# A change to a kernel

A Trainium2 kernel in raw Bass. Each change is traced through the code before it is run; then its result is given, and at the end why.

## The inputs

From the reference program:

~~~python
kernel_name = 'mk_prb_d1_jaxref_r4_5d60d1'
~~~

The reference program's inputs, by name, type and shape:

~~~text
L0_attn_x: float32 [2, 4096, 512]
L0_attn_W_to_kv: float32 [128, 512]
L0_attn_W_compress: float32 [64, 128]
L0_attn_ln_gamma: float32 [64]
L0_attn_ln_beta: float32 [64]
L0_attn_W_q_comp: float32 [64, 64]
L0_attn_W_kv_comp: float32 [128, 64]
L0_attn_W_comp2lat: float32 [128, 64]
L0_attn_W_out_res: float32 [512, 128]
L0_attn_b_out_res: float32 [512]
L0_ffn_router_w: float32 [16, 512]
L0_ffn_gate_w: float32 [16, 512, 256]
L0_ffn_up_w: float32 [16, 512, 256]
L0_ffn_down_w: float32 [16, 256, 512]
L0_ffn_shared_gate_w: float32 [512, 512]
L0_ffn_shared_up_w: float32 [512, 512]
L0_ffn_shared_down_w: float32 [512, 512]
~~~

## The kernel

This version passes the check below. Parts that the changes do not touch are left out, as marked.

~~~python
from contextlib import ExitStack
import math
import numpy as np
import concourse.bass as bass
from concourse import mybir
F32 = mybir.dt.float32
F32R = mybir.dt.float32r
BF16 = mybir.dt.bfloat16
I32 = mybir.dt.int32
ALU = mybir.AluOpType
ACT = mybir.ActivationFunctionType
AX = mybir.AxisListType
P = 128
B, T, D = 2, 4096, 512
N = B * T
E, FE, FS = 16, 256, 512
C = 64
LAT = 128
GT = 4
GROUP = GT * P
NG = N // GROUP
KD = D // P
FC = FS // P
RT = P
AHEAD = 4
NRT = 2 * N // RT + E
TILES = NRT - 1
REGION = 2 * N
LIST = E * REGION + RT
# ... lines 30 to 32 left out
NEG = -1.0e30
# ... lines 34 to 36 left out
def value(ap):
    return ap.bitcast(F32)
# ... lines 39 to 43 left out
def after(eng, sem, value):
    if isinstance(value, int) and value <= 0:
        return
    eng.wait_ge(sem, value)
# ... lines 48 to 76 stand in the diff
        ps = lambda name: ctx.enter_context(nc.psum_tensor(name, [P, 512], F32))
        sem = lambda name: ctx.enter_context(nc.semaphore(name))
# ... lines 79 to 84 left out
        tri = sb("tri", [P, 2, P]); before = sb("before", [P, P], BF16); ones = sb("ones", [P, P], BF16)
        rt = sb("rt", [P, 5, E])
        upto = sb("upto", [P, E, E])
        powers = sb("powers", [P, 3, GT]); gap = [sb(f"gap_{i}", [P, GT]) for i in range(2)]; odds = sb("odds", [P, 2, GT])
        token = sb("token", [P, NG * GT], I32)
        tok = [sb(f"tok_{i}", [P, GT, 2, 2], I32) for i in range(2)]
        x4 = [sb(f"x4_{i}", [P, GT, D]) for i in range(2)]
        xn4 = sb("xn4", [P, GT, D])
# ... lines 93 to 99 stand in the diff
        sg = [sb(f"sg_{i}", [P, GROUP]) for i in range(2)]
        stx = sb("stx", [P, GT, 6]); mvx = sb("mvx", [P, GT, 2]); rsx = sb("rsx", [P, GT])
        stc = sb("stc", [P, GT, 6]); mvc = sb("mvc", [P, GT, 2]); rsc = sb("rsc", [P, GT])
        lc = sb("lc", [P, GT, C + E]); cn = sb("cn", [P, GT, 2, C]); lT = sb("lT", [C + E, GROUP])
        top = sb("top", [P, 2, GT]); pick = sb("pick", [P, 2, GT])
        eq = sb("eq", [P, GT, E]); oh = sb("oh", [P, 2, GT, E]); rest = sb("rest", [P, GT, E])
        mask = sb("mask", [P, GT, E], BF16)
        pb = sb("pb", [P, GT, E]); pk = sb("pk", [P, 2, GT, E]); slotf = sb("slotf", [P, GT, 2])
        slot = [sb(f"slot_{i}", [P, GT, 2], I32) for i in range(2)]
        carry = sb("carry", [P, E])
        chs = sb("chs", [P, GROUP], F32R); t1 = sb("t1", [P, GROUP]); chf = t1; t2 = sb("t2", [P, GROUP])
# ... lines 111 to 120 stand in the diff
        gb = [ps(f"gb{i}") for i in range(4)]
        consts, x_in = sem("consts"), [sem("x_in0"), sem("x_in1")]
# ... lines 123 to 131 left out
        d_done, d_ev = sem("d_done"), sem("d_ev")
# ... lines 133 to 139 left out
        st_xn, hi_done, split_done, ht_done, hh_done = sem("st_xn"), sem("hi_done"), sem("split_done"), sem("ht_done"), sem("hh_done")
# ... lines 141 to 143 left out
        cleared, t_hi = sem("cleared"), sem("t_hi")
        loads = [(ident[:, :], ident_in), (ht[:, :], w_kv), (wcT[:, :], w_compT),
                 (wcr[:, :, C:C + E], routerT.rearrange("(k p) e -> p k e", p=P)),
                 (tri[:, :, :], tri_in.rearrange("a p c -> p a c")), (rt[:, :, :], route_in),
                 *((wqk[h:h + C, i, :], w) for h in (0, C) for i, w in enumerate((w_qk, w_qk_swap))),
                 *((gam[h:h + C, :], gamma) for h in (0, C)), *((bet[h:h + C, :], beta) for h in (0, C)),
                 (bias[:, :], b_out.partition_broadcast(P)),
                 (tile_p[:, :], tile_p_in),
                 (upto[:, :, :], upto_in), (token[:, :], token_in)]
# ... lines 153 to 160 stand in the diff
        def pick_e(ap, n):
            return ap[n] if isinstance(n, int) else ap[bass.ds(n, 1)].rearrange("o a b -> (o a) b")
# ... lines 163 to 178 left out
        def _(sp):
            def load(n, q):
# ... lines 181 to 186 left out
                sp.dma_start(x4[q][:, :, :], pick_g(x_g, n)).then_inc(x_in[q], 16)
                sp.dma_start(cs[q][:, :, :], pick_g(rope_g, n)).then_inc(x_in[q], 16)
            def first():
                load(0, 0)
                for dst, src in loads:
                    sp.dma_start(dst, src).then_inc(consts, 16)
                for dst, src in zip(staged, (sh_gate, sh_up, sh_down)):
# ... lines 194 to 202 stand in the diff
                after(sp, ew_lo, 2 * n + c)
                hold(sp, sp_gate)
                ew_k = ew[:, 0:2 * 2 * FE].rearrange("p (k a f) -> p k a f", a=2, f=FE)
                for a, w in enumerate((gate_w, up_w)):
                    src = pick_e(w, n)[2 * c * P:(2 * c + 2) * P, :].rearrange("(k p) f -> p k f", p=P)
                    sp.dma_start(ew_k[:, :, a, :], src).then_inc(ew_in, 16)
                sp.dma_start(ew[:, 4 * FE:EH], pick_e(down_w, n)[c * P:(c + 1) * P, :]).then_inc(ew_in, 16)
            def store_ew(n, c):
# ... lines 211 to 213 left out
                for a in range(2):
                    sp.dma_start(dst[:, a, c, :], value(ewp[a][:, :])).then_inc(ew_st, 16)
            def store_xn(n):
                sp.wait_ge(xn_done, n + 1)
                hold(sp, sp_gate)
                sp.dma_start(pick_g(xn_g, n), xn4[:, :, :]).then_inc(st_xn, 16)
            def step(s, n, q):
# ... lines 221 to 231 left out
                if s is not None:
                    sp.wait_ge(d_ev, 4 * s + 4)
                    hold(sp, sp_gate)
                    sp.dma_start(pick_g(base_g, s), xb4[1 - q][:, :, :]).then_inc(st_base[1 - q], 16)
            def store_qkv(n, q):
# ... lines 237 to 240 left out
                sp.dma_start(q_d[:, cols], qks[q][0:C, :]).then_inc(st_qkv[q], 16)
                sp.dma_start(k_d[:, cols], qks[q][C:2 * C, :]).then_inc(st_qkv[q], 16)
# ... lines 243 to 245 left out
            for q in range(2):
                sp.wait_ge(st_qkv[q], 48 * NG // 2)
                sp.wait_ge(st_base[q], 16 * NG // 2)
            sp.wait_ge(st_xn, 16 * NG)
            sp.wait_ge(ew_st, 64 * NG)
# ... lines 251 to 367 left out
        def _(act):
# ... lines 369 to 388 left out
            def state_high(n):
                act.wait_ge(cT_done, n + 1)
                after(act, qkv_done, n)
                act.activation(chs[:, :], nb[:, :], ACT.Identity, scale=gam[:, 0:1], bias=bet[:, 0:1]).then_inc(ch_hi, 1)
# ... lines 393 to 427 left out
        def _(dve):
# ... lines 429 to 448 left out
            def compressed(n):
                dve.wait_ge(lback_done, n + 1)
                dve.tensor_copy(lc[:, :, :], nb[:, 0:GT * (C + E)].rearrange("p (j c) -> p j c", j=GT)).then_inc(chain, 1)
# ... lines 452 to 460 left out
            def choose(n):
                rev = rt[:, 0:GT, :]
                lg = lc[:, :, C:C + E]
                wide = lambda ap: ap.unsqueeze(2).broadcast_to([P, GT, E])
                for c in range(2):
                    src = lg if c == 0 else rest[:, :, :]
                    o = 3 + 6 * c
                    dve.tensor_reduce(top[:, c, :], src, AX.X, ALU.max).then_inc(chain, 1)
                    linked(n, o + 1)
                    dve.tensor_tensor(eq[:, :, :], src, wide(top[:, c, :]), ALU.is_equal).then_inc(chain, 1)
                    linked(n, o + 2)
                    dve.tensor_tensor(pb[:, :, :], eq[:, :, :], rev, ALU.mult).then_inc(chain, 1)
                    linked(n, o + 3)
                    dve.tensor_reduce(pick[:, c, :], pb[:, :, :], AX.X, ALU.max).then_inc(chain, 1)
                    linked(n, o + 4)
                    dve.tensor_tensor(oh[:, c, :, :], rev, wide(pick[:, c, :]), ALU.is_equal).then_inc(chain, 1)
                    linked(n, o + 5)
                    if c == 0:
                        dve.scalar_tensor_tensor(out=rest[:, :, :], in0=oh[:, 0, :, :], scalar=-BIG, in1=lg,
                                                 op0=ALU.mult, op1=ALU.add).then_inc(chain, 1)
                        linked(n, 9)
            def mask_and_gap(n, q):
                after(dve, pos_done, n)
                dve.tensor_tensor(mask[:, :, :], oh[:, 0, :, :], oh[:, 1, :, :], ALU.add).then_inc(mask_done, 1)
# ... lines 485 to 492 left out
            def scaled(n):
                dve.wait_ge(ch_hi, n + 1)
                dve.tensor_scalar(chf[:, :], nb[:, :], gam[:, 0:1], bet[:, 0:1], ALU.mult, ALU.add).then_inc(chain, 1)
            def state_low(n):
                linked(n, 15)
                dve.tensor_tensor(chs[C:P, :], chf[C:P, :], value(chs[C:P, :]), ALU.subtract).then_inc(ch_done, 1)
            def slots(n, q):
                dve.wait_ge(pos_done, n + 1)
                dve.tensor_tensor(pb[:, :, :], lb[:, 0:GT * E].rearrange("p (j e) -> p j e", e=E),
                                  carry[:, :].unsqueeze(1).broadcast_to([P, GT, E]), ALU.add).then_inc(chain, 1)
                linked(n, 16)
                dve.tensor_tensor(carry[:, :], lb[:, GT * E:(GT + 1) * E], carry[:, :], ALU.add).then_inc(pos_ev, 1)
# ... lines 505 to 508 left out
                for c in range(2):
                    i = dve.tensor_reduce(slotf[:, :, c], pk[:, c, :, :], AX.X, ALU.add)
                i.then_inc(chain, 1)
                linked(n, 18)
                after(dve, scattered[q], times(n, q) * 8)
# ... lines 514 to 519 stand in the diff
                dve.tensor_tensor(t2[:, :], tb[0][:, :], cs[q][:, 1, :], ALU.mult).then_inc(rope_done, 1)
                after(dve, st_qkv[q], times(n, q) * 3)
# ... lines 522 to 524 left out
                dve.tensor_tensor(qks[q][:, :], t1[:, :], t2[:, :], ALU.add).then_inc(qk_done, 1)
            def hidden(s, f):
# ... lines 527 to 529 left out
                dve.tensor_tensor(ht[:, :], gb[2 * (f % 2) + 1][:, :], sg[f % 2][:, :], ALU.mult).then_inc(ht_done, 1)
            def hidden_low(s, f):
                dve.wait_ge(hh_done, 4 * s + f + 1)
# ... lines 533 to 539 stand in the diff
                    dve.tensor_tensor(xT[q][1][:, :, cols], tb[j % 2][:, :].rearrange("p (k t) -> p k t", k=KD),
                                      value(xT[q][0][:, :, cols]), ALU.subtract).then_inc(t_ev, 1)
            def expert_low(n, c):
                dve.wait_ge(ew_hi, 2 * n + c + 1)
                dve.tensor_tensor(ewp[1][:, :], ew[:, :], value(ewp[0][:, :]), ALU.subtract).then_inc(ew_lo, 1)
            def added(s, q, j):
# ... lines 546 to 548 left out
                dve.tensor_tensor(xb4[q][:, j, :], gb[j][:, :], xb4[q][:, j, :], ALU.add).then_inc(d_ev, 1)
            def first():
# ... lines 551 to 561 left out
                dve.tensor_copy(wcr[:, :, 0:C], nb[:, 0:KD * C].rearrange("p (k c) -> p k c", k=KD)).then_inc(wc_ev, 1)
# ... lines 563 to 565 left out
                dve.tensor_tensor(wcrp[1][:, :, :], wcr[:, :, :], value(wcrp[0][:, :, :]), ALU.subtract).then_inc(wc_ev, 1)
# ... lines 567 to 569 left out
                dve.tensor_tensor(wqkp[1][:, :, :], wqk[:, :, :], value(wqkp[0][:, :, :]), ALU.subtract).then_inc(wqk_ev, 1)
            def weights_low():
                for i, ((high, low), src) in enumerate(zip((wgp, wup, wdp), staged)):
                    dve.wait_ge(hi_done, i + 1)
                    dve.tensor_tensor(low[:, :, :], src, value(high[:, :, :]), ALU.subtract).then_inc(split_done, 1)
                dve.wait_ge(split_done, 3)
            links = [NG * LINKS]
            def link(i):
                links[0] += 1
                i.then_inc(chain, 1)
                dve.wait_ge(chain, links[0])
            def count_tiles():
                dve.wait_ge(xb_done, NG)
                dve.wait_ge(pos_ev, NG)
                link(dve.tensor_tensor(cnt[:, 0, :], carry[:, :], rt[:, GT, :], ALU.subtract))
                link(dve.tensor_scalar(cnt[:, 1, :], cnt[:, 0, :], float(RT - 1), None, ALU.add))
                link(dve.tensor_copy(cnti[:, 0, :], cnt[:, 1, :]))
                link(dve.tensor_scalar(cnti[:, 1, :], cnti[:, 0, :], RT.bit_length() - 1, None, ALU.logical_shift_right))
                link(dve.tensor_scalar(cnt[:, 2, :], cnti[:, 1, :], 1.0, None, ALU.max))
                tiles_b = lambda p, n: cnt[0:p, 2, :].unsqueeze(1).broadcast_to([p, n, E])
                tri_b = x4[1][:, :, :].rearrange("p a b -> p (a b)")[:, 0:E * E].rearrange("p (a b) -> p a b", b=E)
# ... lines 591 to 596 stand in the diff
                link(dve.tensor_reduce(spot[:, 0, :], half[:, :, :], AX.X, ALU.add))
                link(dve.tensor_tensor(half[:, :, :], half[:, :, :], wide(cnt[:, 2, :]), ALU.mult))
                link(dve.tensor_reduce(spot[:, 1, :], half[:, :, :], AX.X, ALU.add))
                link(dve.tensor_tensor(spot[:, 2, :], tile_p[:, :], spot[:, 1, :], ALU.subtract))
                link(dve.scalar_tensor_tensor(out=spot[:, 3, :], in0=spot[:, 0, :], scalar=float(REGION // RT),
                                              in1=spot[:, 2, :], op0=ALU.mult, op1=ALU.add))
                link(dve.tensor_scalar(spot[:, 1, :], spot[:, 3, :], float(E * REGION // RT), None, ALU.min))
                dve.tensor_copy(spoti[:, :], spot[:, 1, :]).then_inc(idx_done, 1)
            def table_of_tiles():
                dve.wait_ge(te_done, 1)
                link(dve.tensor_scalar(small[:, :], lb[0:1, 0:NRT], float(E - 1), 1.0, ALU.min, ALU.add))
                link(dve.tensor_copy(table[:, 0, :], small[:, :]))
                link(dve.tensor_scalar(table[:, 1, :], table[:, 0, :], 1, None, ALU.bitwise_and))
                link(dve.tensor_scalar(cnt[:, 4, :], cnt[:, 3, :], 1.0, None, ALU.add))
                link(dve.tensor_copy(upto_tiles[:, :], cnt[0:1, 4, :]))
                dve.wait_ge(listed_in, 32)
                dve.tensor_copy(listf[0:HT, :, :], listed[0:HT, :, :, 0]).then_inc(lf_done, 1)
# ... lines 614 to 620 stand in the diff
                if n is not None:
                    turned_low(n, q)
# ... lines 623 to 649 left out
                    state_low(n)
                if s is not None:
# ... lines 652 to 657 stand in the diff
                if s is not None:
                    added(s, 1 - q, 0)
# ... lines 660 to 673 left out
        def _(pool):
            def root(n, per, mv, rs, waited, done):
                pool.wait_ge(waited, n + 1)
                hold(pool, pool_gate)
                pool.tensor_scalar(rs[:, :], mv[:, :, 1], LN_EPS, None, ALU.add).then_inc(pool_chain, 1)
# ... lines 679 to 685 left out
            def weighted(n, q):
# ... lines 687 to 693 left out
                pool.tensor_scalar(odds[:, 1, :], odds[:, 0, :], 1.0, None, ALU.add).then_inc(odds_chain, 1)
# ... lines 695 to 697 left out
                pool.tensor_tensor(second_w, odds[:, 0, :], first_w, ALU.mult).then_inc(w_done, 1)
# ... lines 699 to 701 left out
            def step(s, n, q):
                if n is None:
                    return
                root(n, 1, mvc, rsc, mvc_done, rsc_done)
# ... lines 706 to 712 stand in the diff
                        pool.indirect_dma_start(list_d[:, :], bass.IndirectOffsetOnAxis(ap=slot[q][:, j, c:c + 1], axis=0),
                                                tok[q][:, j, c, :], None).then_inc(scattered[q], 16)
# ... lines 715 to 718 left out
                if not known(n, NG - 1):
                    root(n + 1, 0, mvx, rsx, mvx_done, rsx_done)
                    biased(n + 1, 1 - q)
            run(pool, first, step)
# ... lines 723 to 733 stand in the diff
        sem = lambda name: ctx.enter_context(nc.semaphore(name))
        pair = lambda name: [sem(name + "0"), sem(name + "1")]
        FK = FE // P
        w = sb("w", [P, 2, 2, 2, EH], F32R)
        rows = [sb(f"rows_{i}", [P, D]) for i in range(AHEAD)]
        rT = [[sb(f"rT_{i}{c}", [P, KD, RT], F32R) for c in "hl"] for i in range(2)]
        hT = [[sb(f"hT_{i}{c}", [P, FK, RT], F32R) for c in "hl"] for i in range(2)]
        h = [sb(f"eh_{i}", [P, FE]) for i in range(2)]
        sg = [sb(f"esg_{i}", [P, FE]) for i in range(2)]
# ... lines 743 to 749 stand in the diff
        d_done, d_ev = sem("ed_done"), sem("ed_ev")
# ... lines 751 to 753 left out
        def _(sp):
            def load(e, q, at):
                if at is not None:
                    done = sp.value_load(upto_tiles[0:1, at], min_val=1, max_val=NRT + 1)
                    sp.wait_ge(d_ev, done)
                    hold(sp, sp_gate)
                src = ew_d[e] if isinstance(e, int) else ew_d[bass.ds(e, 1)].rearrange("o p a c f -> (o p) a c f")
                for a in range(2):
                    for c in range(2):
                        sp.dma_start(value(w[:, 1 - q, a, c, :]), src[:, a, c, :]).then_inc(w_in[q], 16)
# ... lines 764 to 771 left out
        def _(pe):
# ... lines 773 to 779 left out
            def turn(t):
                pe.wait_ge(rows_in[t % AHEAD], 16 * (t // AHEAD) + 16)
# ... lines 782 to 821 left out
        def _(act):
# ... lines 823 to 830 left out
            def hidden_turned(t):
                act.wait_ge(hb_done, t + 1)
                after(act, d_done, t - 1)
# ... lines 834 to 852 stand in the diff
                dve.wait_ge(t_hi, t + 1)
                dve.tensor_tensor(rT[t % 2][1][:, :, :], tb[t % 2][:, :].rearrange("p (k t) -> p k t", k=KD),
                                  value(rT[t % 2][0][:, :, :]), ALU.subtract).then_inc(t_lo, 1)
            def hidden(t):
                dve.wait_ge(sg_done, t + 1)
                after(dve, hb_done, t - 1)
                dve.tensor_tensor(h[t % 2][:, :], gu[t % 2][:, FE:2 * FE], sg[t % 2][:, :], ALU.mult).then_inc(h_done, 1)
            def hidden_turned(t):
                dve.wait_ge(hT_hi, t + 1)
                dve.tensor_tensor(hT[t % 2][1][:, :, :], hb[t % 2][:, 0:FE].rearrange("p (k t) -> p k t", k=FK),
                                  value(hT[t % 2][0][:, :, :]), ALU.subtract).then_inc(hT_lo, 1)
            turned(0)
            turned(1)
            for t in range(TILES):
                hidden(t)
                if t + 2 < TILES:
# ... lines 869 to 871 left out
        def _(pool):
            def gather(t):
# ... lines 874 to 894 stand in the diff
        sem = lambda name: ctx.enter_context(nc.semaphore(name))
# ... lines 896 to 902 stand in the diff
        qlm = [sb(f"qlm_{i}", [P, GROUP], F32R) for i in range(2)]
        khl = sb("khl", [P, N], F32R); kh1 = sb("kh1", [P, N], F32R)
        va = [sb(f"va_{i}", [P, GT, C]) for i in range(2)]
        vhl = sb("vhl", [P, NG, GT, 2 * C], F32R)
        wc = sb("wc", [LAT, C]); wv = sb("wv3", [C, C]); gam = sb("gam3", [C, 1]); bet = sb("bet3", [C, 1])
        fold = sb("fold", [C, 2, C]); fold2 = sb("fold2", [C, P])
        tri = sb("tri3", [P, 2, P]); future = sb("future", [P, P], BF16); identb = sb("identb", [P, P], BF16)
        mx = sb("mx", [P, GT, QB]); mcol = sb("mcol", [P, GT, CA]); last = sb("last", [P, 2], F32R)
        ex = [sb(f"ex_{i}", [P, GROUP]) for i in range(NE)]
# ... lines 912 to 918 stand in the diff
        sc = [ps(f"sc{i}") for i in range(NSC)]
        ob, pj, nb = ps("ob"), ps("pj"), ps("anb")
        const_in, qkv_in, a_ready, highs, lows = sem("const_in"), pair("qkv_in"), sem("a_ready"), sem("highs"), sem("lows")
        sum_w, fold_ev, mo_done, mo_ev, chain = sem("sum_w"), sem("fold_ev"), sem("mo_done"), sem("mo_ev"), sem("a_chain")
        m_done, m_red, mc_done, mt_done, mrow = sem("m_done"), sem("m_red"), sem("mc_done"), sem("mt_done"), sem("mrow")
# ... lines 924 to 931 stand in the diff
        first_unit = [sum(units[:n]) for n in range(NG + 1)]
# ... lines 933 to 952 left out
        def steps(n):
            ahead = units[n + 1] if n + 1 < NG else 0
# ... lines 955 to 958 left out
        block = ctx.enter_context(nc.Block())
# ... lines 960 to 967 stand in the diff
                for half in (slice(0, C), slice(C, P)):
                    sp.dma_start(qa[q][half, :], q_d[:, at]).then_inc(qkv_in[q], 16)
                    sp.dma_start(ka[q][half, :], k_d[:, at]).then_inc(qkv_in[q], 16)
                sp.dma_start(va[q][:, :, :].rearrange("p j c -> p (j c)"), v_d[n]).then_inc(qkv_in[q], 16)
            load_block(0)
            for dst, src in ((tri[:, :, :], tri_in.rearrange("a p c -> p a c")), (wz, w_kv), (wo, w_outT), (wc[:, :], w_c2l),
# ... lines 974 to 990 stand in the diff
                m, (j, c) = n % QB, divmod(v, n % QB + 1)
# ... lines 992 to 1029 left out
            def project(n, j):
                if n == 0 and j == 0:
                    pe.wait_ge(mo_ev, 4)
                if j == 0:
                    pe.wait_ge(o_ev, n + 1)
                    pe.wait_ge(mrow, min(n + 2, NG))
# ... lines 1036 to 1049 left out
            pe.matmul(ob[0:C, 0:P], wv[:, :], fold[:, :, :].rearrange("c a m -> c (a m)"), start=True, stop=True).then_inc(mo_done, 1)
# ... lines 1051 to 1068 left out
        def _(act):
            def highs_of(n, which):
                q, at = n % 2, slice(n * GROUP, (n + 1) * GROUP)
# ... lines 1072 to 1078 left out
            def maximum_row(n):
                act.wait_ge(mt_done, n + 1)
                act.copy(qlm[n % 2][C:CA, :], nb[C:CA, :]).then_inc(mrow, 1)
# ... lines 1082 to 1112 left out
        def _(dve):
            links = [0]
            def link(i):
                links[0] += 1
                i.then_inc(chain, 1)
                dve.wait_ge(chain, links[0])
            def lows_of(n):
                q, at = n % 2, slice(n * GROUP, (n + 1) * GROUP)
# ... lines 1121 to 1123 left out
                dve.tensor_tensor(qlm[q][0:C, :], qa[q][0:C, :], value(qh[q][0:C, :]), ALU.subtract).then_inc(lows, 1)
            def reduce_max(n, v):
# ... lines 1126 to 1129 left out
                dve.tensor_reduce(mx[:, j, c:c + 1], mb[g % 2][:, 0:w], AX.X, ALU.max).then_inc(m_red, 1)
            def negated_max(n):
# ... lines 1132 to 1134 left out
                dve.tensor_reduce(mcol[:, :, C], mx[:, :, 0:m + 1], AX.X, ALU.max, negate=True).then_inc(mc_done, 1)
            def probability_low(n, kb):
                if not by_pool[first_unit[n] + kb]:
                    make_low(dve, n, kb)
            def output_low(n):
# ... lines 1140 to 1152 stand in the diff
            dve.memset(mcol[:, :, :], 0.0)
            for q in range(2):
                dve.memset(value(qlm[q][C:P, :]), 0.0)
            dve.memset(value(kh1[C:P, :]), 0.0).then_inc(a_ready, 1)
# ... lines 1157 to 1162 left out
            dve.tensor_copy(future[:, :], tri[:, 1, :]).then_inc(a_ready, 1)
            dve.tensor_tensor(wz, wz, wo, ALU.add).then_inc(sum_w, 1)
            dve.tensor_scalar(fold[:, 0, :], fold[:, 0, :], gam[:, 0:1], None, ALU.mult).then_inc(fold_ev, 1)
            dve.wait_ge(fold_ev, 1)
            dve.tensor_copy(fold[:, 0, C - 1:C], bet[:, :]).then_inc(fold_ev, 1)
            dve.wait_ge(fold_ev, 2)
            dve.tensor_copy(fold[:, 1, :], fold[:, 0, :]).then_inc(fold_ev, 1)
# ... lines 1170 to 1173 left out
            dve.tensor_tensor(mop[1][:, :], mo2, value(mop[0][:, :]), ALU.subtract).then_inc(mo_ev, 1)
# ... lines 1175 to 1187 left out
                output_low(n)
            for j in range(GT):
# ... lines 1190 to 1196 stand in the diff
                for d in range(GT):
                    u = first_unit[n] + GT * (n % QB) + d
                    pool.wait_ge(e_done, u + 1)
                    for buf in (ex[u % NE], prp[u % NP][0]):
                        part = buf[:, d * P:(d + 1) * P]
# ... lines 1202 to 1207 stand in the diff
    angle = np.arange(T, dtype=f)[:, None] * inv[None, :]
    cos, sin = np.cos(angle).astype(f), np.sin(angle).astype(f)
    cos = np.concatenate([cos, cos], axis=1).T
    sin = np.concatenate([-sin, sin], axis=1).T
    one = np.stack([np.concatenate([cos, cos]), np.concatenate([sin, sin])], axis=1)
    seq = one.reshape(2 * C, 2, QB, GROUP).transpose(2, 0, 1, 3)
    return np.ascontiguousarray(np.concatenate([seq] * B))
def shape_tables():
    f = np.float32
    i = np.arange(P)
    tri = np.stack([(i[:, None] < i[None, :]).astype(f), np.where(i[None, :] > i[:, None], f(NEG), f(0)).astype(f)])
    rev = np.tile((E - np.arange(E)).astype(f), (P, GT, 1))
    start = np.tile((np.arange(E) * REGION).astype(f), (P, 1, 1))
    upto = (np.arange(E)[None, :] <= np.arange(E)[:, None]).astype(f)
    upto = np.tile(upto, (P, 1, 1))
    token = np.arange(N, dtype=np.int32).reshape(NG * GT, P).T
    tile_p = (np.arange(P)[:, None] + np.array([0, NRT // 2])[None, :]).astype(f)
# ... lines 1225 to 1232 stand in the diff
    a = {name: np.asarray(v) for name, v in inputs.items()}
# ... lines 1234 to 1240 stand in the diff
        "w_qk": np.concatenate([wqT, wkT], axis=1), "w_qk_swap": np.concatenate([swap(wqT), swap(wkT)], axis=1),
        "w_vT": wvT, "w_c2l": a["L0_attn_W_comp2lat"], "w_outT": a["L0_attn_W_out_res"].T, "b_out": a["L0_attn_b_out_res"],
        "routerT": a["L0_ffn_router_w"].T, "gate_w": a["L0_ffn_gate_w"], "up_w": a["L0_ffn_up_w"],
# ... lines 1244 to 1250 stand in the diff
    args = {name: nc.dram_tensor(name, v.shape, mybir.dt.from_np(v.dtype), kind="ExternalInput").ap()
            for name, v in arrays.items()}
    out = nc.dram_tensor("out", (B, T, D), F32, kind="ExternalOutput").ap()
# ... lines 1254 to 1256 left out
~~~

## The check

Each version is built for the chip and then run in the instruction-level simulator with its race detector on. The run must end, and the outputs must be finite and agree with the reference within bounds. A version can fail by a data race, a semaphore race, a deadlock, NaN or inf, wrong values, a read of memory that it has not written, or a refusal by the build. The simulator fills memory that was never written with NaN and refuses most reads of bytes that still belong to an earlier tile. The race detector takes semaphore waits and drains, with what follows from them, as order. Queue order serves between TensorE's matmuls and transposes, except in the row-tile case below; on another engine it does not order a compute instruction's write after an earlier compute instruction's read, whatever the distance. It also counts as data races, when nothing orders them, two engines on one PSUM bank and 32-partition quadrant, reads included; two matmuls from different row tiles of one tiling mode into one bank and quadrant; and two Pool instructions in which different Q7 cores both read or both write the same 16 partitions, the cores being counted from each operand's start partition. A wait on an engine's compute instruction covers its earlier compute instructions. Most reads of SBUF or PSUM bytes last written under another tensor's name are refused, padding included.

## Change 1, to the kernel above

~~~diff
--- before.py
+++ after.py
@@ -48,29 +48,32 @@
 def hold(eng, gate):
     eng.sem_inc(gate, 1)
 def build(nc, x, w_kv, w_compT, gamma, beta, w_qk, w_qk_swap, w_vT, w_c2l, w_outT, b_out, routerT,
-          gate_w, up_w, down_w, sh_gate, sh_up, sh_down, rope, ident_in, tri_in, route_in, upto_in, token_in, tile_p_in, fold_in, blank_in, out):
+          gate_w, up_w, down_w, sh_gate, sh_up, sh_down, rope, ident_in, tri_in, route_in, upto_in, token_in, tile_p_in, fold_in, out):
     q_d = nc.dram_tensor("q_scratch", (C, N), F32, kind="Internal").ap()
     k_d = nc.dram_tensor("k_scratch", (C, N), F32, kind="Internal").ap()
     v_d = nc.dram_tensor("v_scratch", (NG, P, GT * C), F32, kind="Internal").ap()
-    base_d = nc.dram_tensor("base_scratch", (N + P, D), F32, kind="Internal").ap()
+    base_d = nc.dram_tensor("base_scratch", (N, D), F32, kind="Internal").ap()
     ew_d = nc.dram_tensor("expert_parts", (E, P, 2, 2, EH), F32, kind="Internal").ap()
-    xn_d = nc.dram_tensor("xn_scratch", (N + P, D), F32, kind="Internal").ap()
+    xn_d = nc.dram_tensor("xn_scratch", (N, D), F32, kind="Internal").ap()
     list_d = nc.dram_tensor("token_list", (LIST, 2), I32, kind="Internal").ap()
+    rows_out = nc.dram_tensor("rows_out", (TILES * RT, D), F32, kind="Internal").ap()
     with ExitStack() as ctx:
         keep = lambda name, shape, dt: ctx.enter_context(nc.sbuf_tensor(name, shape, dt))
         ident = keep("ident", [P, P], F32)
+        slots_all = keep("slots_all", [P, NG * GT, 2], I32)
         table = keep("table", [1, 2, NRT], I32)
         upto_tiles = keep("upto_tiles", [1, E], I32)
         ids_all = keep("ids_all", [P, NRT], I32)
         w_tiles = keep("w_tiles", [P, NRT], F32)
         prepare(nc, x, w_kv, w_compT, gamma, beta, w_qk, w_qk_swap, w_vT, b_out, routerT, sh_gate, sh_up,
                 sh_down, rope, ident_in, tri_in, route_in, upto_in, token_in, tile_p_in, q_d, k_d, v_d, base_d, xn_d, list_d,
-                ident, table, upto_tiles, ids_all, w_tiles, ew_d, gate_w, up_w, down_w, blank_in)
-        routed(nc, ew_d, xn_d, base_d, ident, table, upto_tiles, ids_all, w_tiles)
-        attend(nc, w_kv, w_c2l, w_outT, tri_in, q_d, k_d, v_d, base_d, out, ident, w_vT, gamma, beta, fold_in)
+                ident, slots_all, table, upto_tiles, ids_all, w_tiles, ew_d, gate_w, up_w, down_w)
+        routed(nc, ew_d, xn_d, rows_out, ident, table, upto_tiles, ids_all, w_tiles)
+        attend(nc, w_kv, w_c2l, w_outT, tri_in, q_d, k_d, v_d, base_d, rows_out, out, ident, slots_all,
+               w_vT, gamma, beta, fold_in)
 def prepare(nc, x, w_kv, w_compT, gamma, beta, w_qk, w_qk_swap, w_vT, b_out, routerT, sh_gate, sh_up,
             sh_down, rope, ident_in, tri_in, route_in, upto_in, token_in, tile_p_in, q_d, k_d, v_d, base_d, xn_d, list_d,
-            ident, table, upto_tiles, ids_all, w_tiles, ew_d, gate_w, up_w, down_w, blank_in):
+            ident, slots_all, table, upto_tiles, ids_all, w_tiles, ew_d, gate_w, up_w, down_w):
     ctx = ExitStack()
     with ctx:
         sb = lambda name, shape, dt=F32: ctx.enter_context(nc.sbuf_tensor(name, shape, dt))
@@ -93,7 +96,7 @@
         xb4 = [sb(f"xb4_{i}", [P, GT, D]) for i in range(2)]
         xT = [[sb(f"xT_{i}{c}", [P, KD, GROUP], F32R) for c in "hl"] for i in range(2)]
         cs = [sb(f"cs_{i}", [P, 2, GROUP]) for i in range(2)]
-        zeros = value(xT[1][1][:, :, :]).rearrange("p k t -> p (k t)")[:, 0:LIST // P // 3]
+        zeros = value(xT[1][1][:, :, :]).rearrange("p k t -> p (k t)")[:, 0:2 * LIST // P // 3]
         h = [sb(f"h_{c}", [P, FC, GROUP], F32R) for c in "hl"]
         ht = sb("ht", [P, GROUP])
         ew = sb("ew", [P, EH]); ewp = [sb(f"ew_{c}", [P, EH], F32R) for c in "hl"]
@@ -111,10 +114,12 @@
         qks = [sb(f"qks_{i}", [P, GROUP]) for i in range(2)]
         vs = [sb(f"vs_{i}", [P, GT, C]) for i in range(2)]
         cnt = sb("cnt", [P, 6, E]); cnti = sb("cnti", [P, 2, E], I32)
+        NS = NG * GT * 2
+        se = sb("se", [P, NS]); sp_ = sb("sp_", [P, NS]); sei = sb("sei", [P, NS], I32)
         small = sb("small", [1, NRT])
         HT = NRT // 2
         half = sb("half", [P, 2, E]); spot = sb("spot", [P, 4, 2]); spoti = sb("spoti", [P, 2], I32)
-        listed = sb("listed", [P, 2, P, 2], I32); listf = sb("listf", [P, 2, P])
+        listed = xn4[:, 0, :].bitcast(I32).rearrange("p (c a b) -> p c a b", a=P, b=2); listf = xn4[:, 1, 0:2 * P].rearrange("p (c a) -> p c a", a=P)
         tile_p = sb("tile_p", [P, 2])
         tb = [ps("tb0"), ps("tb1")]
         lb, nb = ps("lb"), ps("nb")
@@ -153,8 +158,8 @@
         CONSTS = 16 * len(loads)
         staged = (x4[1][:, :, :], xb4[1][:, :, :], xb4[0][:, :, :])
         x_g = x.rearrange("(g j p) d -> g p j d", j=GT, p=P)
-        base_g = base_d[0:N, :].rearrange("(g j p) d -> g p j d", j=GT, p=P)
-        xn_g = xn_d[0:N, :].rearrange("(g j p) d -> g p j d", j=GT, p=P)
+        base_g = base_d.rearrange("(g j p) d -> g p j d", j=GT, p=P)
+        xn_g = xn_d.rearrange("(g j p) d -> g p j d", j=GT, p=P)
         rope_g = rope
         def pick_g(ap, n):
             return ap[n] if isinstance(n, int) else ap[bass.ds(n, 1)].rearrange("o p j d -> p (o j) d")
@@ -194,9 +199,7 @@
                     sp.dma_start(dst, src.rearrange("(k p) f -> p k f", p=P)).then_inc(weights_in, 16)
                 sp.wait_ge(setup, 1)
                 for part in range(3):
-                    sp.dma_start(list_d.rearrange("(a p c) o -> a p (c o)", a=3, p=P)[part], blank_in).then_inc(cleared, 16)
-                for spare in (xn_d, base_d):
-                    sp.dma_start(spare[N:N + P, :], zeros[:, 0:D]).then_inc(cleared, 16)
+                    sp.dma_start(list_d.rearrange("(a p c) o -> a p (c o)", a=3, p=P)[part], zeros.bitcast(I32)).then_inc(cleared, 16)
                 store_xn(0)
                 load_ew(0, 0)
             def load_ew(n, c):
@@ -514,6 +517,7 @@
                 at = slice(n * GT, (n + 1) * GT) if isinstance(n, int) else bass.ds(n * GT, GT)
                 dve.tensor_copy(tok[q][:, :, :, 0], token[:, at].unsqueeze(2).broadcast_to([P, GT, 2]))
                 dve.tensor_copy(slot[q][:, :, :], slotf[:, :, :]).then_inc(slot_done, 1)
+                dve.tensor_copy(slots_all[:, at, :], slotf[:, :, :])
             def roped(n, q):
                 dve.wait_ge(qkv_done, n + 1)
                 dve.tensor_tensor(t1[:, :], nb[:, :], cs[q][:, 0, :], ALU.mult)
@@ -533,7 +537,7 @@
                 dve.tensor_tensor(h[1][:, f, :], ht[:, :], value(h[0][:, f, :]), ALU.subtract).then_inc(h_done, 1)
             def turned_low(n, q):
                 if known(n, 1):
-                    dve.wait_ge(cleared, 80)
+                    dve.wait_ge(cleared, 48)
                 for j in range(GT):
                     dve.wait_ge(t_hi, 4 * n + j + 1)
                     cols = slice(j * P, (j + 1) * P)
@@ -591,6 +595,20 @@
                 link(dve.tensor_tensor(tri_b, upto[:, :, :], tiles_b(P, E), ALU.mult))
                 link(dve.tensor_reduce(cnt[:, 3, :], tri_b, AX.X, ALU.add))
                 link(dve.tensor_tensor(cnt[:, 4, :], cnt[:, 3, :], cnt[:, 2, :], ALU.subtract))
+                link(dve.tensor_scalar(cnt[:, 5, :], cnt[:, 4, :], float(RT), None, ALU.mult))
+            def find_rows():
+                slots = slots_all[:, :, :].rearrange("p t c -> p (t c)")
+                link(dve.tensor_scalar(sei[:, :], slots, REGION.bit_length() - 1, None, ALU.logical_shift_right))
+                link(dve.tensor_copy(se[:, :], sei[:, :]))
+                link(dve.scalar_tensor_tensor(out=sp_[:, :], in0=se[:, :], scalar=-float(REGION), in1=slots,
+                                              op0=ALU.mult, op1=ALU.add))
+                hot = x4[0][:, :, :].rearrange("p a b -> p (a b)").rearrange("p (s e) -> p s e", e=E)
+                rev_b = rt[:, 0, :].unsqueeze(1).broadcast_to([P, NS, E])
+                link(dve.tensor_scalar(se[:, :], se[:, :], -1.0, float(E), ALU.mult, ALU.add))
+                link(dve.tensor_tensor(hot, se[:, :].unsqueeze(2).broadcast_to([P, NS, E]), rev_b, ALU.is_equal))
+                link(dve.tensor_tensor(hot, hot, cnt[:, 5, :].unsqueeze(1).broadcast_to([P, NS, E]), ALU.mult))
+                link(dve.tensor_reduce(se[:, :], hot, AX.X, ALU.add))
+                link(dve.tensor_tensor(slots, se[:, :], sp_[:, :], ALU.add))
             def find_spots():
                 wide = lambda ap: ap.unsqueeze(1).broadcast_to([P, 2, E])
                 link(dve.tensor_tensor(half[:, :, :], tile_p[:, :].unsqueeze(2).broadcast_to([P, 2, E]), wide(cnt[:, 3, :]), ALU.is_ge))
@@ -614,7 +632,7 @@
             def numbers_of_tiles():
                 dve.wait_ge(li_done, 1)
                 dve.tensor_copy(ids_all[:, :], nb[:, 0:NRT])
-                dve.tensor_copy(w_tiles[:, :], nb[:, NRT:2 * NRT])
+                link(dve.tensor_copy(w_tiles[:, :], nb[:, NRT:2 * NRT]))
             def step(s, n, q):
                 if s is not None:
                     hidden(s, 0)
@@ -652,6 +670,7 @@
                     hidden_low(s, 3)
                 if n is None:
                     numbers_of_tiles()
+                    find_rows()
                 if n is not None:
                     slots(n, q)
                     roped(n, q)
@@ -706,7 +725,7 @@
                 weighted(n, q)
                 pool.wait_ge(slot_done, n + 1)
                 pool.wait_ge(w_done, n + 1)
-                pool.wait_ge(cleared, 80)
+                pool.wait_ge(cleared, 48)
                 hold(pool, pool_gate)
                 for j in range(GT):
                     for c in range(2):
@@ -723,11 +742,12 @@
             for q in range(2):
                 pool.wait_ge(scattered[q], 128 * NG // 2)
             pool.wait_ge(idx_done, 1)
+            pool.wait_ge(st_xn, 16 * NG)
             for c in range(2):
                 pool.indirect_dma_start(listed[0:HT, c, :, :].rearrange("p a b -> p (a b)"), None, list_d.rearrange("(r c) o -> r (c o)", c=P),
                                         bass.IndirectOffsetOnAxis(ap=spoti[0:HT, c:c + 1], axis=0)).then_inc(listed_in, 16)
             pool.wait_ge(listed_in, 32)
-def routed(nc, ew_d, xn_d, base_d, ident, table, upto_tiles, ids_all, w_tiles):
+def routed(nc, ew_d, xn_d, rows_out, ident, table, upto_tiles, ids_all, w_tiles):
     with ExitStack() as ctx:
         sb = lambda name, shape, dt=F32: ctx.enter_context(nc.sbuf_tensor(name, shape, dt))
         ps = lambda name: ctx.enter_context(nc.psum_tensor(name, [P, 512], F32))
@@ -743,7 +763,7 @@
         res = [sb(f"res_{i}", [P, D]) for i in range(2)]
         tb, gu, hb, db = [[ps(f"e{n}{i}") for i in range(2)] for n in ("tb", "gu", "hb", "db")]
         w_in, w_ready = pair("w_in"), sem("w_ready")
-        rows_in, landed = [sem(f"rows_in{i}") for i in range(AHEAD)], sem("landed")
+        rows_in, stored = [sem(f"rows_in{i}") for i in range(AHEAD)], pair("rstored")
         t_done, t_hi, t_lo = sem("et_done"), sem("et_hi"), sem("et_lo")
         gu_done, sg_done, h_done = sem("egu_done"), sem("esg_done"), sem("eh_done")
         hb_done, hT_hi, hT_lo = sem("ehb_done"), sem("ehT_hi"), sem("ehT_lo")
@@ -834,19 +854,28 @@
                 act.copy(hT[t % 2][0][:, :, :], hb[t % 2][:, 0:FE].rearrange("p (k t) -> p k t", k=FK)).then_inc(hT_hi, 1)
             def downed(t):
                 act.wait_ge(d_done, t + 1)
-                after(act, landed, 16 * (t - 1))
+                after(act, stored[t % 2], 16 * (t // 2))
                 act.activation(res[t % 2][:, :], db[t % 2][:, :], ACT.Copy, scale=w_tiles[:, t:t + 1]).then_inc(d_ev, 1)
+            def store(t):
+                act.wait_ge(d_ev, t + 2)
+                act.dma_start(rows_out[t * RT:(t + 1) * RT, :], res[t % 2][:, :]).then_inc(stored[t % 2], 16)
             act.sem_inc(d_ev, 1)
             turned(0)
             turned(1)
             for t in range(TILES):
                 silu(t)
+                if t > 1:
+                    store(t - 2)
                 if t + 2 < TILES:
                     turned(t + 2)
                 if t > 0:
                     downed(t - 1)
                 hidden_turned(t)
+            store(TILES - 2)
             downed(TILES - 1)
+            store(TILES - 1)
+            act.wait_ge(stored[0], 16 * (TILES - TILES // 2))
+            act.wait_ge(stored[1], 16 * (TILES // 2))
         @block.vector
         def _(dve):
             def turned(t):
@@ -874,21 +903,10 @@
                 after(pool, t_done, t - AHEAD + 1)
                 pool.indirect_dma_start(rows[t % AHEAD][:, :], None, xn_d[:, :],
                                         bass.IndirectOffsetOnAxis(ap=ids_all[:, t:t + 1], axis=0)).then_inc(rows_in[t % AHEAD], 16)
-            def scatter(t):
-                pool.wait_ge(d_ev, t + 2)
-                after(pool, landed, 16 * t)
-                pool.indirect_dma_start(base_d[:, :], bass.IndirectOffsetOnAxis(ap=ids_all[:, t:t + 1], axis=0),
-                                        res[t % 2][:, :], None, compute_op=ALU.add).then_inc(landed, 16)
-            for t in range(AHEAD):
+            for t in range(TILES):
                 gather(t)
-            for t in range(TILES):
-                if t > 0:
-                    scatter(t - 1)
-                if t + AHEAD < TILES:
-                    gather(t + AHEAD)
-            scatter(TILES - 1)
-            pool.wait_ge(landed, 16 * TILES)
-def attend(nc, w_kv, w_c2l, w_outT, tri_in, q_d, k_d, v_d, base_d, out, ident, w_vT, gamma, beta, fold_in):
+def attend(nc, w_kv, w_c2l, w_outT, tri_in, q_d, k_d, v_d, base_d, rows_out, out, ident, slots_all,
+           w_vT, gamma, beta, fold_in):
     with ExitStack() as ctx:
         sb = lambda name, shape, dt=F32: ctx.enter_context(nc.sbuf_tensor(name, shape, dt))
         ps = lambda name: ctx.enter_context(nc.psum_tensor(name, [P, 512], F32))
@@ -896,7 +914,7 @@
         pair = lambda name: [sem(name + "0"), sem(name + "1")]
         KB = T // P
         NE, NP, NSC = 3, 5, 3
-        LAG = 3
+        LAG, NB = 3, 4
         SCALE = C ** -0.5
         qa, ka = [[sb(f"{n}_{i}", [P, GROUP]) for i in range(2)] for n in ("qa", "ka")]
         qh = [sb(f"qh_{i}", [P, GROUP], F32R) for i in range(2)]
@@ -912,7 +930,7 @@
         prp = [[sb(f"pr_{i}{c}", [P, GROUP], F32R) for c in "hl"] for i in range(NP)]
         oT = [sb(f"oT_{c}", [P, GROUP], F32R) for c in "hl"]; mop = [sb(f"mo_{c}", [P, D], F32R) for c in "hl"]
         lr = sb("lr", [P, 2 * GT])
-        base = [sb(f"base_{i}", [P, GT, D]) for i in range(2)]
+        base = [sb(f"base_{i}", [P, GT, D]) for i in range(NB)]
         folds = sb("folds", [P, 4, D])
         wz, wo, mo, mo2 = folds[:, 0, :], folds[:, 1, :], folds[0:C, 2, :], folds[:, 3, :]
         mb = [ps("mb0"), ps("mb1")]
@@ -924,8 +942,9 @@
         s_done, e_done, sel_done, pv_done = sem("s_done"), sem("e_done"), sem("sel_done"), sem("pv_done")
         dve_low, pool_low, o_hi = sem("dve_low"), sem("pool_low"), sem("o_hi")
         o_ev, l_done, l_ev, p_done, p_ev = sem("o_ev"), sem("al_done"), sem("l_ev"), sem("p_done"), sem("p_ev")
-        base_in, out_st = pair("base_in"), pair("out_st")
-        base_g = base_d[0:N, :].rearrange("(g j p) d -> g p j d", j=GT, p=P)
+        base_in, out_st = [[sem(f"{name}{i}") for i in range(NB)] for name in ("base_in", "out_st")]
+        one_in, two_in = sem("one_in"), sem("two_in")
+        base_g = base_d.rearrange("(g j p) d -> g p j d", j=GT, p=P)
         out_g = out.rearrange("b t d -> (b t) d").rearrange("(g j p) d -> g p j d", j=GT, p=P)
         CONSTS = 16 * 8
         units = [GT * (n % QB + 1) for n in range(NG)]
@@ -960,8 +979,11 @@
         @block.sync
         def _(sp):
             def load_base(n):
-                after(sp, out_st[n % 2], 16 * (n // 2))
-                sp.dma_start(base[n % 2][:, :, :], base_g[n]).then_inc(base_in[n % 2], 16)
+                after(sp, out_st[n % NB], 16 * (n // NB))
+                sp.dma_start(base[n % NB][:, :, :], base_g[n]).then_inc(base_in[n % NB], 16)
+            def store_out(n):
+                sp.wait_ge(p_ev, GT * n + GT)
+                sp.dma_start(out_g[n], base[n % NB][:, :, :]).then_inc(out_st[n % NB], 16)
             def load_block(n):
                 q, at = n % 2, slice(n * GROUP, (n + 1) * GROUP)
                 after(sp, lows, n - 1)
@@ -974,17 +996,18 @@
                              (wv[:, :], w_vT), (gam[:, :], gamma), (bet[:, :], beta), (fold[:, 0, :], fold_in)):
                 sp.dma_start(dst, src).then_inc(const_in, 16)
             load_block(1)
+            for n in range(NB):
+                load_base(n)
             for n in range(NG):
-                load_base(n)
                 if n + 2 < NG:
                     load_block(n + 2)
                 if n:
-                    sp.wait_ge(p_ev, GT * n)
-                    sp.dma_start(out_g[n - 1], base[(n - 1) % 2][:, :, :]).then_inc(out_st[(n - 1) % 2], 16)
-            sp.wait_ge(p_ev, GT * NG)
-            sp.dma_start(out_g[NG - 1], base[(NG - 1) % 2][:, :, :]).then_inc(out_st[(NG - 1) % 2], 16)
-            for q in range(2):
-                sp.wait_ge(out_st[q], 16 * NG // 2)
+                    store_out(n - 1)
+                    if n - 1 + NB < NG:
+                        load_base(n - 1 + NB)
+            store_out(NG - 1)
+            for b in range(NB):
+                sp.wait_ge(out_st[b], 16 * NG // NB)
         @block.tensor
         def _(pe):
             def max_scores(n, v):
@@ -1140,13 +1163,13 @@
                 dve.wait_ge(o_hi, n + 1)
                 dve.tensor_tensor(oT[1][:, :], ob[:, :], value(oT[0][:, :]), ALU.subtract).then_inc(o_ev, 1)
             def combine(n, j):
-                q, t = n % 2, GT * n + j
+                t = GT * n + j
                 if j == 0:
                     dve.wait_ge(l_done, n + 1)
                     link(dve.reciprocal(lr[:, :], nb[:, 0:2 * GT]))
                     dve.sem_inc(l_ev, 1)
-                    dve.wait_ge(base_in[q], 16 * (n // 2) + 16)
-                row = base[q][:, j, :]
+                    dve.wait_ge(two_in, 16 * GT * (n + 1))
+                row = base[n % NB][:, j, :]
                 dve.wait_ge(p_done, t + 1)
                 dve.scalar_tensor_tensor(out=row, in0=pj[:, :], scalar=lr[:, 2 * j:2 * j + 1], in1=row,
                                          op0=ALU.mult, op1=ALU.add).then_inc(p_ev, 1)
@@ -1190,7 +1213,18 @@
                 combine(NG - 1, j)
         @block.gpsimd
         def _(pool):
+            def gather(n, c):
+                if c == 0:
+                    pool.wait_ge(base_in[n % NB], 16 * (n // NB) + 16)
+                else:
+                    pool.wait_ge(one_in, 16 * GT * (n + 1))
+                for j in range(GT):
+                    pool.indirect_dma_start(base[n % NB][:, j, :], None, rows_out[:, :],
+                                            bass.IndirectOffsetOnAxis(ap=slots_all[:, GT * n + j, c:c + 1], axis=0),
+                                            compute_op=ALU.add).then_inc((one_in, two_in)[c], 16)
+            gather(0, 0)
             for n in range(NG):
+                gather(n, 1)
                 for kb in range(units[n]):
                     if by_pool[first_unit[n] + kb]:
                         make_low(pool, n, kb)
@@ -1202,6 +1236,8 @@
                         i = pool.affine_select(out=part, in_=part, pattern=[[1, P]], compare_op=ALU.is_ge, fill=0.0,
                                                base=0, channel_multiplier=-1)
                     i.then_inc(sel_done, 1)
+                if n + 1 < NG:
+                    gather(n + 1, 0)
 def rope_tables():
     f = np.float32
     inv = f(1.0) / np.power(f(10000.0), np.arange(0, C, 2, dtype=f) / f(C)).astype(f)
@@ -1225,8 +1261,7 @@
     fold = np.eye(C, dtype=f)
     fold[C - 1, :] = -1
     fold[:, C - 1] = 0
-    spare = np.stack([N + np.arange(P * (LIST // P // 3), dtype=np.int32) % P, np.zeros(P * (LIST // P // 3), np.int32)], axis=1)
-    return np.eye(P, dtype=f), tri, np.concatenate([rev, start], axis=1), upto, token, tile_p, fold, spare.reshape(P, -1)
+    return np.eye(P, dtype=f), tri, np.concatenate([rev, start], axis=1), upto, token, tile_p, fold
 def kernel(**inputs):
     import concourse.bacc as bacc
     from concourse.bass_utils import run_bass_kernel_spmd
@@ -1234,7 +1269,7 @@
     wq, wkv = a["L0_attn_W_q_comp"], a["L0_attn_W_kv_comp"]
     wqT, wkT, wvT = wq.T, wkv[:C].T, wkv[C:].T
     swap = lambda w: np.concatenate([w[:, C // 2:], w[:, :C // 2]], axis=1)
-    ident, tri, route, upto, token, tile_p, fold, blank = shape_tables()
+    ident, tri, route, upto, token, tile_p, fold = shape_tables()
     arrays = {
         "x": a["L0_attn_x"].reshape(N, D), "w_kv": a["L0_attn_W_to_kv"], "w_compT": a["L0_attn_W_compress"].T,
         "gamma": a["L0_attn_ln_gamma"][:, None], "beta": a["L0_attn_ln_beta"][:, None],
@@ -1244,7 +1279,7 @@
         "down_w": a["L0_ffn_down_w"], "sh_gate": a["L0_ffn_shared_gate_w"], "sh_up": a["L0_ffn_shared_up_w"],
         "sh_down": a["L0_ffn_shared_down_w"], "rope": rope_tables(), "ident_in": ident, "tri_in": tri,
         "route_in": route, "upto_in": upto, "token_in": token, "tile_p_in": tile_p,
-        "fold_in": fold, "blank_in": blank,
+        "fold_in": fold,
     }
     arrays = {name: np.ascontiguousarray(v) for name, v in arrays.items()}
     nc = bacc.Bacc("TRN2", target_bir_lowering=False, num_devices=1)
~~~

### Trace

1. The hunks, in order.
- build: `blank_in` goes; `base_d` and `xn_d` shrink to N rows; `rows_out` (TILES*RT, D) and the kept `slots_all` [P, 64, 2] I32 are added.
- prepare: `zeros` widens; `se`, `sp_`, `sei` are added; `listed` and `listf` become views of `xn4`; `cleared` falls from 80 to 48; `slots_all` is filled; `cnt[:, 5, :]` and `find_rows` are added; Pool waits on `st_xn`.
- routed: the scatter-add into `base_d` and `landed` go; ACT stores `res` into `rows_out` on `stored[0..1]`.
- attend: four `base` buffers, with `base_in` and `out_st` of four each; Pool gathers with add on `one_in` and `two_in`; DVE waits on `two_in`.
- Host: the blank table goes.

2. Clearing the list. LIST = 16*16384+128 = 262272, so c = 262272/384 = 683 and a row of one part is 1366 int32. `2 * LIST // P // 3` = 1366, within the 2048 columns of `xT[1][1]`. The memset that fills `zeros` is on a line left out; its extent cannot be checked. Three DMAs give 48, the value both waiters use. A blank entry is now id 0, weight 0: it gathers row 0 of `xn_d` and yields a zero row, and nothing is scattered any more.

3. `listed` on `xn4`. Row 0 holds 512 words = 2*128*2; `listf` takes 256 words of row 1. Could the gather overwrite `xn4` while it is still read? Pool waits `st_xn` at 256, all 16 stores, and `idx_done`, which follows DVE's `t_hi` waits for every group in `turned_low`, hence PE's transposes. DVE writes `listf` after `listed_in` 32, so after the same waits. The bytes keep the name `xn4`, and the rows read, 0:72, are the rows gathered.

4. `slots_all` while it is filled. The copy reads `slotf` after `slot_done`; the next group's `tensor_reduce` rewrites `slotf`. The next group's `linked` waits are on later DVE instructions, and such a wait covers the earlier copy. The copy adds nothing to `chain`, so the LINKS count holds.

5. `find_rows`. REGION = 16384, shift 14. A slot e*16384+r gives `sei` = e, `sp_` = r, then `se` = 16-e, which matches `rev` at e only. `hot` is 128*16 = 2048 words of `x4[0]`. DVE waited `xb_done` at NG in `count_tiles`, after the last use of x by `biased`; other readers of `x4[0]` stand on lines left out. `cnt[:, 5, :]` = 128 * (inclusive minus own tiles), computed before `cnt[:, 4, :]` is reused. The result is 128*start+r, below 143*128, since the sum of ceilings is at most floor((16384+16*127)/128) = 143. All integers are below 2^24, which the Trainium skill's VectorE page gives as exact. Every step is linked, and the mixed int32 and fp32 inputs are converted on read.

6. Stores in routed. `d_ev` starts at 1, so after `downed(t)` it is t+2, the value `store(t)` waits for. Trip 0: no store. Trip 2: `store(0)` waits 2, supplied by `downed(0)` in trip 1. `downed(2)`, in trip 3, waits `stored[0]` 16, from `store(0)` issued in trip 2. Last: `store(141)`, `downed(142)` waits 16*71 (tiles 0 to 140 even), `store(142)`. Totals are 72 and 71, as waited. One store per semaphore is in flight: `store(t+2)` follows `downed(t+2)`, which waited for `store(t)`. Pool's gathers keep `t_done` as their guard.

7. Space in attend. `base` adds 16384 bytes. Printed: q/k/lows 16384, kh 65536, va and vhl 34816, small ones about 4.4 KB, ex 6144, prp 20480, oT and mop 8192, base 32768, folds 8192, kept about 3.4 KB: near 200300 of about 212,800. It fits.

8. SP in attend. `load_base(0..3)` runs at once; in trip n, `store_out(n-1)` then `load_base(n+3)`, which waits `out_st[(n-1)%4]` at 16*((n+3)//4). For n=1: load 4 waits 16, the store of 0. For n=12: load 15 waits `out_st[3]` 48, the stores of 3, 7, 11. Each semaphore ends at 64 = 16*16//4. No cycle appears: `gather(n, 0)` needs `base_in`, whose load needs `p_ev` of n-4 only.

9. First additions. `gather(n, 0)` waits the base load, then raises `one_in` by 64 in four DMAs on four distinct `j` rows. `gather(n, 1)` waits `one_in` at 64*(n+1). `gather(n+1, 0)` is issued after that wait, so no later increment of `one_in` is in flight while it is waited on. The two adds into one row are therefore separated, as the skill's DMA page asks for accumulating DMAs. This closes.

10. Second additions. Is `two_in` as clean? DVE's `dve.wait_ge(two_in, 16 * GT * (n + 1))` for n=0 asks for 64. Pool's order is gather(0,0), gather(0,1), the selects of block 0, gather(1,0), then gather(1,1), again on `two_in`. Before gather(1,1) Pool waits `e_done` for the units of block 0 and `one_in` 128. Neither is an increment made after DVE's wait in `combine(0, 0)`: that wait stands behind `l_done` 1, later than block 0's exponentials. No printed Pool line waits on `two_in`, `p_ev` or `l_ev`. `base[1]` and `base[0]` are different buffers, so `base_in` and `out_st` do not hold gather(1,1) either: load 1 is made up front.

11. So can gather(1,1)'s increments meet the wait for 64 while gather(0,1) has not all landed? On the printed waits, yes: 48 from three DMAs of block 0 plus 16 from block 1 make 64. Completion of gather(1,0) is waited on, and it was issued later on the same queue than gather(0,1). The skill's DMA page says that a semaphore increment lands only after earlier writes of that SDMA engine, which could save the silicon here; but it also says two DMAs in flight sharing a semaphore can pass such a wait early, and that the ordering to rely on is the completion semaphore. The check counts only waits, drains and what follows from them. gather(0,1)'s completion is waited on by DVE alone.

12. A middle trip, n=7: the wait is for 512, while gather(8,1) may already be raising `two_in`, Pool having needed `e_done` of block 7 and `one_in` 576. The hidden lines of `make_low` come after gather(n+1,1) in trip n+1; in trip n they serve units of block n, which precede `combine(n)`. The last trip, n=15, has no successor and is clean.

13. Weighing. Addresses, arithmetic, space and the routed stores close. What remains is the shared `two_in`: its wait in `combine` can be met by different increments, from block 0 on. The same looseness could be reported as a race on `base[0]`, but the wait itself is the ambiguous item. Only a checker that takes the order of one Pool queue's completions would let it through. The forecast is a semaphore race on `two_in`.

Verdict before the run: it fails with a semaphore race (chance of passing: 27 in 100).

### Result

The version passed the check. It also gave the right result on a Trainium2 chip.

## Why change 1 passed

A near version was refused by the build:

~~~text
AssertionError: ran out of SBUF while allocating tensor listed (dt.int32[128, 2, 128, 2]); need 2048B, have 1784B (base=227560, top=229344)
  line 1288, in kernel: build(nc, **args, out=out)
  line 68, in build: prepare(nc, x, w_kv, w_compT, gamma, beta, w_qk, w_qk_swap, w_vT, b_out, routerT, sh_gate, sh_up,
  line 122, in prepare: listed = sb("listed", [P, 2, P, 2], I32); listf = sb("listf", [P, 2, P])
  line 79, in <lambda>: sb = lambda name, shape, dt=F32: ctx.enter_context(nc.sbuf_tensor(name, shape, dt))
~~~

From that version to this one:

~~~diff
--- before.py
+++ after.py
@@ -57,5 +57,5 @@
     xn_d = nc.dram_tensor("xn_scratch", (N, D), F32, kind="Internal").ap()
     list_d = nc.dram_tensor("token_list", (LIST, 2), I32, kind="Internal").ap()
-    rows_out = nc.dram_tensor("rows_out", (NRT * RT, D), F32, kind="Internal").ap()
+    rows_out = nc.dram_tensor("rows_out", (TILES * RT, D), F32, kind="Internal").ap()
     with ExitStack() as ctx:
         keep = lambda name, shape, dt: ctx.enter_context(nc.sbuf_tensor(name, shape, dt))
@@ -120,5 +120,5 @@
         HT = NRT // 2
         half = sb("half", [P, 2, E]); spot = sb("spot", [P, 4, 2]); spoti = sb("spoti", [P, 2], I32)
-        listed = sb("listed", [P, 2, P, 2], I32); listf = sb("listf", [P, 2, P])
+        listed = xn4[:, 0, :].bitcast(I32).rearrange("p (c a b) -> p c a b", a=P, b=2); listf = xn4[:, 1, 0:2 * P].rearrange("p (c a) -> p c a", a=P)
         tile_p = sb("tile_p", [P, 2])
         tb = [ps("tb0"), ps("tb1")]
@@ -743,4 +743,5 @@
                 pool.wait_ge(scattered[q], 128 * NG // 2)
             pool.wait_ge(idx_done, 1)
+            pool.wait_ge(st_xn, 16 * NG)
             for c in range(2):
                 pool.indirect_dma_start(listed[0:HT, c, :, :].rearrange("p a b -> p (a b)"), None, list_d.rearrange("(r c) o -> r (c o)", c=P),
~~~

The easiest break was space in `prepare`. The near version kept `listed = sb("listed", [P, 2, P, 2], I32)` beside the new buffers. The message gives 2048B needed and 1784B left. `slots_all` takes 512 bytes per partition, and `se`, `sp_` and `sei` take 1536, together 2048; without them 3832 would be left, enough for the 2048 of `listed`, 1024 of `listf` and 8 of `tile_p`. With them only 1784 remains. The passing version makes `listed` and `listf` views of `xn4`, so just `tile_p` is left to place. The deciding rule, from the message, is that the allocator must find the bytes.

The reuse holds by `pool.wait_ge(st_xn, 16 * NG)`: all 16 stores of `xn4` have finished reading before the gather writes it. The view without that wait was not run.

The sharing of `two_in` holds by Pool's order. `gather(n + 1, 1)` is issued only after `one_in` reaches 64*(n+2), so after `gather(n+1, 0)`, queued behind `gather(n, 1)`, completes. By the Trainium skill's DMA page each of the 16 engines posts its increment after every earlier write of that engine. `two_in` therefore holds 64*(n+1) before another increment can come. That the race detector reasons likewise is likely; the pass does not show its rule.

The trace in hindsight. Step 11 went wrong: "On the printed waits, yes: 48 from three DMAs of block 0 plus 16 from block 1 make 64." `gather(1, 1)` is issued only after `one_in` reaches 128, which needs all of `gather(1, 0)`, issued on Pool after `gather(0, 1)`. The step itself cited the strongly ordered increment, then assumed without checking that it gives no order. Since a Pool DMA posts from all 16 engines, full completion of the later gather puts block 0's 64 increments on `two_in` first. The shared-semaphore warning concerns DMAs in flight together; here the `one_in` wait separates them. Steps 12 and 13 inherit the error, and the race on `base[0]` named in step 13 is absent from the passing version for the same reason.

Step 3 closed the `xn4` view correctly but did not see that space forced it. Step 7's sum recounts, yet its limit of about 212,800 does not match the message's `top=229344`; whether the DMA scratch lies below that base is not shown.

To carry over. When Pool's indirect DMAs of successive blocks share a semaphore, check whether Pool waits for the full completion of a later DMA on that queue before it issues the next block's. When new buffers push an old one into a view of another tensor, check that every earlier reader has been waited for.
